# A change to a kernel

A Trainium2 kernel in raw Bass. Each change is traced through the code before it is run; then its result is given, and at the end why.

## The inputs

From the reference program:

~~~python
kernel_name = 'mk_seq_preln_d1_jaxref_r4_edf942'
_drawn_inputs = setup_inputs
def setup_inputs(seed: int=0):
    np.random.seed(seed)
    _w = jnp.asarray
    def _L0_attn_setup():
        import jax, jax.numpy as jnp
        import numpy as np
        import math
        B, S, D = (8, 512, 256)
        def _trunc_normal(key, shape, fan_in, fan_out):
            std = math.sqrt(2.0 / (fan_in + fan_out))
            return jax.random.truncated_normal(key, -3.0, 3.0, shape, jnp.float32) * std
        key = jax.random.key(seed)
        kx, kq, kk, kv, ko = jax.random.split(key, 5)
        return {'in_features': jax.random.normal(kx, (B, S, D), jnp.float32), 'Wq': _trunc_normal(kq, (D, D), D, D), 'Wk': _trunc_normal(kk, (D, D), D, D), 'Wv': _trunc_normal(kv, (D, D), D, D), 'Wo': _trunc_normal(ko, (D, D), D, D)}
    _L0_attn_in = _L0_attn_setup()
    def _L0_ffn_setup():
        import jax, jax.numpy as jnp
        import numpy as np
        E = 8
        D = 256
        H = 512
        TOP_K = 2
        key = jax.random.key(seed)
        k_x, k_g, k_w1, k_w2 = jax.random.split(key, 4)
        B, S = (4, 512)
        inp = {'input': jax.random.normal(k_x, (B, S, D), dtype=jnp.float32), 'Wg': jax.random.normal(k_g, (D, E), dtype=jnp.float32) * 0.02, 'W1': jax.random.normal(k_w1, (E, D, H), dtype=jnp.float32) * 0.02, 'b1': jnp.zeros((E, H), dtype=jnp.float32), 'W2': jax.random.normal(k_w2, (E, H, D), dtype=jnp.float32) * 0.02, 'b2': jnp.zeros((E, D), dtype=jnp.float32)}
        return inp
    _L0_ffn_in = _L0_ffn_setup()
    _d = {'L0_attn_in_features': _L0_attn_in['in_features'], 'L0_attn_Wq': _L0_attn_in['Wq'], 'L0_attn_Wk': _L0_attn_in['Wk'], 'L0_attn_Wv': _L0_attn_in['Wv'], 'L0_attn_Wo': _L0_attn_in['Wo'], 'L0_ffn_Wg': _L0_ffn_in['Wg'], 'L0_ffn_W1': _L0_ffn_in['W1'], 'L0_ffn_b1': _L0_ffn_in['b1'], 'L0_ffn_W2': _L0_ffn_in['W2'], 'L0_ffn_b2': _L0_ffn_in['b2']}
    _x0 = _d['L0_attn_in_features']
    _d['L0_attn_in_features'] = jax.random.normal(jax.random.fold_in(jax.random.key(seed), 1), (1, 4096, 256), dtype=_x0.dtype)
    del _x0
    return _d
def setup_inputs(seed=0):
    import zlib
    import numpy as np
    out = dict(_drawn_inputs(seed))
    spreads = {'L0_ffn_b1': (0.0, 0.365), 'L0_ffn_b2': (0.0, 0.1)}
    factors = {}
    for name, (base, spread) in spreads.items():
        noise = np.random.default_rng([zlib.crc32(name.encode()), seed]).standard_normal(out[name].shape)
        drawn = base * np.exp(spread * noise) if base else spread * noise
        out[name] = jnp.asarray(drawn.astype(out[name].dtype))
    for name, factor in factors.items():
        out[name] = (out[name] * factor).astype(out[name].dtype)
    return out
~~~

## The kernel

This version passes the check below. Parts that the changes do not touch are left out, as marked.

~~~python
from contextlib import ExitStack
import numpy as np
import concourse.bass as bass
from concourse import mybir
F32, F32R, I32, U32 = (mybir.dt.float32, mybir.dt.float32r, mybir.dt.int32, mybir.dt.uint32)
ALU, ACT, AX = mybir.AluOpType, mybir.ActivationFunctionType, mybir.AxisListType
BF16 = mybir.dt.bfloat16
P = 128
S, D, E, H = 4096, 256, 8, 512
DC, HC = D // P, H // P
NT = S // P
NP2 = NT // 2
SCALE = 1.0 / float(np.sqrt(D))
EPS = 1e-5
LOW = -3.0e38
REGION = S + P
ZERO_TILE = E * REGION
ROW = D + 4
C_TOK, C_E1, C_GD, C_G2 = D, D + 1, D + 2, D + 3
E_BITS = E.bit_length() - 1
FU = 8
FT = 2 * S // P + E - 1
TAB = 12
NA = 40
RA = NA // FU
assert NA <= 4 * (TAB + 1) - (E - 1) and NA % FU == 0
FR = FT // FU
REST = FT - FR * FU
FTP = (FR + 1) * FU
SPARE = FTP - 2 * S // P
OUT_ROWS = S + (1 + SPARE) * P
VW, VL, WW = D + E + 2, D + E, D + 2 * E
ORDER = (0, 1, 2) + tuple(range(NP2 - 1, 2, -1))
BIG = ORDER.index(NP2 - 1)
SEQ = (0, 1, 2, NP2 - 1) + tuple(range(3, NP2 - 1))
AT = {p: j for j, p in enumerate(SEQ)}
LEAD, SUB_AHEAD, EXP_AHEAD, LOW_AHEAD = 5, 3, 2, 1
SLOTS = 21
RING = SLOTS * 4 * P
UNITS = [(b, i) for b in ORDER for i in range(b + 1)]
PLACE = [k for k, b in enumerate(ORDER) for _ in range(b + 1)]
NU = len(UNITS)
def first(k):
    return PLACE.index(k)
def last(k):
    return first(k) + ORDER[k]
def pair_of(u):
    b, i = UNITS[u]
    return b if i == 0 else i - 1
def steps_of_units():
    products = []
    for u in range(NU):
        k = PLACE[u]
        if k <= BIG:
            products.append(max(last(k) + LEAD, products[-1] + 1 if products else 0))
        else:
            products.append(products[-1] + 1)
    scores = list(range(NU))
    for u in reversed(range(last(BIG) + 1, NU)):
        k = PLACE[u]
        scores[u] = products[first(k)] - LEAD - 1 - (last(k) - u)
        if u + 1 < NU:
            scores[u] = min(scores[u], scores[u + 1] - 1)
    assert all(a < b for a, b in zip(scores, scores[1:]))
    return scores, products
SC_STEP, PV_STEP = steps_of_units()
STEPS = PV_STEP[-1] + 1
# ... lines 68 to 76 stand in the diff
L_STEP = [s + 1 for s in OUT_STEP]
R_STEP = [s + 3 for s in OUT_STEP]
COPY_STEP = R_STEP[TAB] + 3
def ring_slots():
    free = [T_STEP[k] or 0 if k < NP2 else 0 if k < SLOTS - 2 else V_STEP[-1] for k in range(SLOTS)]
    holder, slot, held = [None] * SLOTS, [], []
    for u in range(NU):
        k = max(k for k in range(SLOTS) if free[k] <= SC_STEP[u] and (holder[k] is None or free[k] < SC_STEP[u]))
        slot.append(k)
        held.append(holder[k])
        holder[k], free[k] = u, PV_STEP[u]
    return slot, held, holder
SLOT, HELD, LAST_IN = ring_slots()
def products_until(byte0, byte1):
    size = 4 * 4 * P
    return max(LAST_IN[k] + 1 for k in range(byte0 // size, min((byte1 - 1) // size, SLOTS - 1) + 1))
W_LAST = [max(u for u in range(NU) if pair_of(u) // 2 == e) for e in range(E)]
W_ORDER = sorted(range(E), key=lambda e: W_LAST[e])
W1_STEP = [max(SC_STEP[W_LAST[e]], V_STEP[-1]) + 1 for e in W_ORDER]
W2_LOAD = [PV_STEP[W_LAST[e]] + 1 for e in W_ORDER]
W1_WAIT, W2_WAIT = 3, 4
W2_STEP = [s + W2_WAIT for s in W2_LOAD]
EARLY_W2 = E - 2
assert W1_STEP[-1] + W1_WAIT < END and W2_STEP[EARLY_W2 - 1] + 1 < END and R_STEP[-1] < END
LOAD_STEP = SC_STEP[-1] + 2
ROWS_STEP = STEPS - 4
CHOOSE_TURN, MASK_TURN, STATS_TURN, SCALE_TURN, RANK_TURN, NORM_TURN, SLOTS_TURN, SCATTER_TURN = 3, 2, 4, 4, 6, 7, 8, 9
TAB_TURN, TAB_PS_TURN, TAB_COPY_TURN = 9, 14, 15
def moe_block(nc, x, wq, wk, wv, wo, wg, w1, b1, w2, b2, out):
    xg = nc.dram_tensor("xg_rows", (ZERO_TILE + SPARE * P, ROW), F32, kind="Internal").ap()
    x_tiles = x[0].rearrange("(n p) d -> p n d", p=P)
    out_tiles = out.rearrange("(n p) d -> p n d", p=P)
    es = ExitStack()
    with es:
        def sb(name, shape, dt=F32, stack=es):
            return stack.enter_context(nc.sbuf_tensor(name, shape, dt))
        def sem(name):
            return es.enter_context(nc.semaphore(name))
        ident = sb("ident", [P, P])
        ones_e = sb("ones_e", [P, E])
        upper = sb("upper", [P, P], BF16)
        ones_h = sb("ones_h", [P, P], BF16)
        base_row = sb("base_row", [P, 2, E], BF16)
        causal = sb("causal", [P, P])
        half_neg = sb("half_neg", [P, 2])
        one_zero = sb("one_zero", [P, 2])
        iota_e = sb("iota_e", [P, E])
        tok_ids = sb("tok_ids", [P, NT], I32)
        wg_sb = sb("wg_sb", [P, DC, E])
        wg_c = sb("wg_c", [P, DC, E])
        wog = sb("wog", [P, DC, E])
        x_logit = sb("x_logit", [P, NT, E])
        logit = sb("logit", [P, 2, 2, E])
        pad_row = sb("pad_row", [P, ROW])
        tile_e = sb("tile_e", [P, FTP])
        tab_i = sb("tab_i", [P, 2, FTP], I32)
        tab_words = sb("tab_words", [P, FR + 1], I32)
        word_of = sb("word_of", [P, FR + 1], BF16)
        cnt = sb("cnt", [P, 4, E])
        full = sb("full", [P, 2, E])
        done = sb("done", [P, E + 1])
        past = sb("past", [P, 2, E])
        tab_c = sb("tab_c", [P, 4])
        tab_cb = sb("tab_cb", [P, 1], BF16)
        cnt_i = sb("cnt_i", [P, E], I32)
# ... lines 142 to 146 left out
        mv = sb("mv", [P, NP2, 2, 2])
        x_var = sb("x_var", [P, NP2, 2])
        x_rstd = sb("x_rstd", [P, NP2, 2])
        x_std = sb("x_std", [P, NP2, 2])
        x_bias = sb("x_bias", [P, NP2, 2])
# ... lines 152 to 183 left out
            ring_all = sb("ring", [P, RING + 4 * (WW - D)], F32, under)
        ring_lo_all = A("ring_lo", [P, RING + 4 * (WW - D)], F32R)
        ring, ring_lo = (r[:, 0:RING].rearrange("p (k n) -> p k n", n=4 * P) for r in (ring_all, ring_lo_all))
        p_hi = A("p_hi", [P, 2, 4 * P], F32R)
        max_all = A("max_all", [P, 2 * P])
        wb_0 = (SLOTS - 2) * 4 * P
# ... lines 190 to 219 left out
        ps = es.enter_context(nc.psum_tensor("ps", [P, 8, 512], F32))
        ps_s, ps_m, ps_o = ps[:, 0:2, :], ps[:, 2, :], ps[:, 3:5, 0:VW]
        ps_x, ps_v, ps_r = ps[:, 5, :], ps[:, 6:8, 0:WW], ps[:, 7, :]
# ... lines 223 to 232 left out
        x_loaded = [sem(f"x_loaded{j}") for j in range(NP2)]
        x_stats1, x_stats, x_eps, x_scaled, x_normed = map(
            sem, ("x_stats1", "x_stats", "x_eps", "x_scaled", "x_normed"))
        xt_ps, xt_hi_done, xt_done = map(sem, ("xt_ps", "xt_hi_done", "xt_done"))
        v_ps, v_hi_done, v_done = map(sem, ("v_ps", "v_hi_done", "v_done"))
        q_ps, q_hi_done, q_done = map(sem, ("q_ps", "q_hi_done", "q_done"))
        scores_ps, scores_saved, masked, max_chain, block_max_done = map(
            sem, ("scores_ps", "scores_saved", "masked", "max_chain", "block_max_done"))
# ... lines 241 to 268 left out
        def at_step(steps, s):
            return [n for n, at_s in enumerate(steps) if at_s == s]
# ... lines 271 to 299 left out
        def _(sp):
# ... lines 301 to 313 left out
            def load_w1(e):
                sp.wait_ge(scores_ps, W_LAST[e] + 1)
                sp.wait_ge(v_ps, NP2)
# ... lines 317 to 331 left out
            for j in range(2, NP2):
# ... lines 333 to 335 left out
            for s in range(END):
                for k in at_step(OUT_STEP, s):
                    store_x1(k)
                for n in at_step(W1_STEP, s):
                    load_w1(W_ORDER[n])
                for n in at_step(W2_LOAD, s):
                    load_w2(W_ORDER[n])
                if s == LOAD_STEP:
                    sp.wait_ge(scores_ps, NU)
                    sp.wait_ge(max_t_ps, NP2)
# ... lines 346 to 357 left out
                for k in at_step(R_STEP, s):
                    if k + 2 < NP2:
# ... lines 360 to 363 left out
            store_x1(NP2 - 1)
            for k in range(2):
                sp.wait_ge(x1_stored[k], 16 * NP2 // 2)
# ... lines 367 to 394 left out
        def _(pe):
# ... lines 396 to 404 left out
            x_bank, r_bank = [None], [None]
            def take(bank, free_at):
                if bank[0] is not None:
                    pe.wait_ge(*bank[0])
                bank[0] = free_at
            def transpose_x(j, dst):
                pe.wait_ge(x_normed, j + 1)
                for c in range(DC):
                    for a in range(2):
                        ins = nc.tensor.transpose(dst[:, c * 2 * P + a * P:c * 2 * P + (a + 1) * P],
                                                  x_at(j)[:, a, c * P:(c + 1) * P], ident[:])
                ins.then_inc(xt_ps, 1)
            def values(j):
                p = SEQ[j]
                pe.wait_ge(xt_done, j + 1)
                if j > 0:
                    pe.wait_ge(v_done, j)
                take(r_bank, (v_done, j + 1))
# ... lines 423 to 428 left out
            def queries(k):
                j = AT[ORDER[k]]
                pe.wait_ge(xt_done, j + 1)
                take(x_bank, (q_done, k + 1))
                for m in range(DC):
                    col = slice(m * P, (m + 1) * P)
                    ins = three(ps_x[:, m * 2 * P:(m + 1) * 2 * P],
# ... lines 436 to 438 left out
            def scores(u):
# ... lines 440 to 442 left out
                if k <= BIG:
                    pe.wait_ge(xt_done, AT[pair_of(u)] + 1)
# ... lines 445 to 454 left out
            def transpose_rows(t, u, early):
                pe.wait_ge(xf_loaded[u], 16 * (t // FU + 1) if isinstance(t, int) else 16 * early)
                if isinstance(t, int) and t == 0:
                    pe.wait_ge(max_all_done, NP2)
# ... lines 459 to 476 left out
            def weigh_values(u):
                (b, i), k = UNITS[u], PLACE[u]
                if k <= BIG:
# ... lines 480 to 498 left out
            def rank(b):
                pe.wait_ge(hot_ready, b + 1)
                take(r_bank, (slots_ready, b + 1))
# ... lines 502 to 504 left out
                nc.tensor.matmul(ps_rank, ones_h[:], flat(cums), start=False, stop=True).then_inc(rank_ps, 1)
            def count_rows(b):
                pe.wait_ge(hot_ready, b + 1)
                take(r_bank, None)
                nc.tensor.matmul(ps_count, ones_h[:], base_row[:, 0], start=True, stop=False)
                nc.tensor.matmul(ps_count, ones_h[:], cums[:, 1], start=False, stop=False)
                nc.tensor.matmul(ps_count, ones_h[:], mask[:, 1], start=False, stop=True).then_inc(counts_ps, 1)
            def spread_tables(n):
                pe.wait_ge(tab_c_ready, n + 1)
                take(r_bank, (tab_ready, n + 1))
                for k in range(3):
                    nc.tensor.transpose(ps_tab[:, k], tab_c[:, k:k + 1].to_broadcast([P, P]), ident[:])
                nc.tensor.matmul(ps_word, tab_cb[:].to_broadcast([P, P]), word_of[:], start=True, stop=True
                                 ).then_inc(tab_ps, 1)
            pe.wait_ge(consts_ready, 1)
            pe.wait_ge(wqk_loaded, 32)
            for ic in range(DC):
                for oc in range(DC):
                    ins = nc.tensor.matmul(ps_a[:, ic * D:(ic + 1) * D], raw[:, 0, oc, ic * P:(ic + 1) * P],
                                           raw[:, 1, oc, :], start=(oc == 0), stop=(oc == DC - 1))
            ins.then_inc(wstage_ps, 1)
            pe.wait_ge(wg_loaded, 16)
            for c in range(DC):
                ins = nc.tensor.matmul(ps_mean[:, 0:E], mean_of, wg_sb[:, c], start=c == 0, stop=c == DC - 1)
            ins.then_inc(wg_mean_ps, 1)
            pe.wait_ge(wvo_loaded, 32)
            for oc in range(DC):
                for cc in range(DC):
                    ins = nc.tensor.transpose(ps_wot[:, oc * D + cc * P:oc * D + (cc + 1) * P],
                                              raw[:, 3, cc, oc * P:(oc + 1) * P], ident[:])
            ins.then_inc(wstage_ps, 1)
            pe.wait_ge(wg_c_ready, 1)
            for oc in range(DC):
                for cc in range(DC):
                    ins = nc.tensor.matmul(ps_wog[:, oc * E:(oc + 1) * E], raw[:, 3, cc, oc * P:(oc + 1) * P],
                                           wg_c[:, cc], start=(cc == 0), stop=(cc == DC - 1))
            ins.then_inc(wog_ps, 1)
            transpose_x(0, ps_x)
            transpose_x(1, ps_r)
            pe.wait_ge(wstage_sb, 2)
            for dc in range(DC):
                for oc in range(DC):
                    ins = nc.tensor.matmul(ps_b[:, dc * D:(dc + 1) * D], raw[:, 2, oc, dc * P:(dc + 1) * P],
                                           wot[:, oc, :], start=(oc == 0), stop=(oc == DC - 1))
            pe.wait_ge(wog_ready, 1)
            for dc in range(DC):
                for oc in range(DC):
                    ins = nc.tensor.matmul(ps_wbg[:, dc * E:(dc + 1) * E], raw[:, 2, oc, dc * P:(dc + 1) * P],
                                           wog[:, oc], start=(oc == 0), stop=(oc == DC - 1))
            ins.then_inc(wstage_ps, 1)
            x_bank[0], r_bank[0] = (xt_done, 1), (xt_done, 2)
            queries(0)
            pe.wait_ge(wstage_sb, 3)
            values(0)
            queries(1)
            for s in range(END):
                for p in at_step(V_STEP, s):
# ... lines 562 to 570 stand in the diff
                    rank(b)
                if s == COPY_STEP:
                    spread_tables(0)
                if s in SC_AT:
                    scores(SC_AT[s])
                for k in at_step(MAX_STEP, s):
# ... lines 577 to 582 stand in the diff
                    transpose_rows(0, 0, 1)
                if s == ROWS_STEP + 2:
                    transpose_rows(1, 1, 1)
            def up(t, u, e):
                pe.wait_ge(fx_done, t + 1)
                if not (isinstance(t, int) and t < 2):
                    pe.wait_ge(h_done, t - 1)
                w = lambda m, c: m[:, c, bass.ds(e, 1), :].rearrange("p a n -> p (a n)")
                three(ps[:, u % 2, :], [((fx_hi[:, u % 2, c], fx_lo[:, u % 2, c]), (w(w1_hi, c), w(w1_lo, c)))
                                        for c in range(DC)]).then_inc(h_ps, 1)
            def down(t, u, e):
                pe.wait_ge(ht_done, t + 1)
                if not (isinstance(t, int) and t < 2):
                    pe.wait_ge(y_biased, t - 1)
                w = lambda m, c: m[:, bass.ds(e, 1), c * D:(c + 1) * D].rearrange("p a n -> p (a n)")
                three(f_y[:, u % 2], [((ht_hi[:, u % 2, c], ht_lo[:, u % 2, c]), (w(w2_hi, c), w(w2_lo, c)))
                                              for c in range(HC)]).then_inc(y_ps, 1)
            def transpose_h(t, u):
                pe.wait_ge(h_done, t + 1)
                if not (isinstance(t, int) and t < 2):
                    pe.wait_ge(ht_done, t - 1)
                for c in range(HC):
                    ins = nc.tensor.transpose(f_h[:, u % 2, c * P:(c + 1) * P], h_sb[:, u % 2, c * P:(c + 1) * P], ident[:])
                ins.then_inc(ht_ps, 1)
            pe.wait_ge(scores_saved, NU)
            pe.wait_ge(w1_done, E)
            def turn(t, u, r):
                up(t, u, expert(words, u))
                if not (isinstance(t, int) and t in (0, FT - 1)):
                    transpose_rows(t + 1, (u + 1) % FU, r + 1 if u < FU - 1 else r + 2)
                if isinstance(t, int) and t == RANK_TURN:
                    count_rows(NP2 - 1)
                    rank(NP2 - 1)
                if isinstance(t, int) and t == TAB_PS_TURN:
                    spread_tables(1)
                if not (isinstance(t, int) and t < 2):
                    if isinstance(t, int) and t == 2:
                        pe.wait_ge(w2_done, E)
                        pe.wait_ge(logit_ready, NP2)
                    down(t - 2, (u - 2) % FU, expert(words, u - 2))
                transpose_h(t, u)
            regs = word_registers(pe)
            load_word(pe, regs, 0)
            pe.reg_mov(regs[0], regs[1])
            words = next_words(pe, regs)
            load_word(pe, regs, 1)
            for u in range(FU):
                turn(u, u, 0)
            words = next_words(pe, regs)
            for u in range(FU):
                turn(FU + u, u, 1)
                if u == FU // 2:
                    load_word(pe, regs, 2)
            with pe.Fori(2, RA - 1) as r:
                words = next_words(pe, regs)
                for u in range(FU):
                    turn(r * FU + u, u, r)
# ... lines 640 to 654 left out
        def _(act):
            copy = nc.scalar.copy
            def normalise(j):
                act.wait_ge(x_scaled, j + 1)
                for a in range(2):
                    ins = nc.scalar.activation(x_at(j)[:, a], x_at(j)[:, a], ACT.Identity, bias=x_bias[:, j, a:a + 1],
                                               scale=x_rstd[:, j, a:a + 1])
                ins.then_inc(x_normed, 1)
            def xt_high(j, src):
                act.wait_ge(xt_ps, j + 1)
                copy(xt_hi[:, :, toks(j)], to3(src, 2 * P)).then_inc(xt_hi_done, 1)
# ... lines 666 to 671 left out
            def q_high(k):
                act.wait_ge(q_ps, k + 1)
                copy(q_hi[:, k % 2], to3(ps_x, 2 * P)).then_inc(q_hi_done, 1)
            def save_scores(u):
                act.wait_ge(scores_ps, u + 1)
                if HELD[u] is not None:
# ... lines 678 to 689 left out
                if u >= 2:
                    act.wait_ge(pv_done, u - 1)
                copy(p_hi[:, u % 2, 0:width(u)], slot(u)).then_inc(p_hi_done, 1)
            def x2_normalise(k):
                act.wait_ge(x1_scaled, k + 1)
                for a in range(2):
                    if k >= 2:
                        act.wait_ge(scattered[2 * (k % 2) + a], 32 * (k // 2))
                    nc.scalar.activation(rows[:, 2 * (k % 2) + a, 0:D], x1[:, k % 2, a], ACT.Identity,
                                         bias=x1_bias[:, a:a + 1], scale=x1_rstd[:, a:a + 1]).then_inc(x2_ready, 1)
            def gate_exp(k):
                act.wait_ge(gap_ready, k + 1)
                act.wait_ge(x1_scaled, k + 1)
                if k > 0:
                    act.wait_ge(row_ready, k)
                for a in range(2):
                    ins = nc.scalar.activation(ex[:, a:a + 1], top_gap[:, a:a + 1], ACT.Exp, scale=x1_rstd[:, a:a + 1])
                ins.then_inc(ex_ready, 1)
            def w1_high(e):
                act.wait_ge(w1_loaded[e], 16)
                copy(w1_hi[:, :, e], w1_lo[:, :, e].bitcast(F32)).then_inc(w1_hi_done, 1)
            def fx_high(t, u):
                act.wait_ge(fx_ps, t + 1)
                if not (isinstance(t, int) and t < 2):
                    act.wait_ge(h_ps, t - 1)
                copy(fx_hi[:, u % 2].rearrange("p c n -> p (c n)"), f_x).then_inc(fx_hi_done, 1)
            def w2_high(e):
                act.wait_ge(w2_loaded[e], 16)
                copy(w2_hi[:, e, 0:HC * D], w2_lo[:, e, 0:HC * D].bitcast(F32)).then_inc(w2_hi_done, 1)
            act.dma_start(wg_sb[:], wg.rearrange("(c p) e -> p c e", p=P)).then_inc(wg_loaded, 16)
            for j in range(2):
                act.dma_start(x_at(j), x_tiles[:, 2 * SEQ[j]:2 * SEQ[j] + 2, :]).then_inc(x_loaded[j], 16)
            normalise(0)
            normalise(1)
            act.wait_ge(wstage_ps, 1)
            copy(wa_hi[:].rearrange("p c n -> p (c n)"), ps_a).then_inc(wstage_hi, 1)
            act.wait_ge(wstage_ps, 2)
            copy(wot.rearrange("p c n -> p (c n)"), ps_wot).then_inc(wstage_sb, 1)
            act.wait_ge(wog_ps, 1)
            copy(wog[:].rearrange("p c e -> p (c e)"), ps_wog).then_inc(wog_ready, 1)
            xt_high(0, ps_x)
            xt_high(1, ps_r)
            act.wait_ge(wstage_ps, 3)
            copy(wb_hi[:, :, D:VL], to3(ps_wbg, E))
            copy(wb_hi[:, :, VL:WW], wg_c[:])
            copy(wb_hi[:, :, 0:D], to3(ps_b, D)).then_inc(wstage_hi, 1)
            act.wait_ge(consts_ready, 1)
            normalise(2)
            normalise(3)
            q_high(0)
            v_high(0)
            q_high(1)
            act.wait_ge(dump_ready, 16)
            act.wait_ge(digit_ready, 4)
            copy(v_hi[:, :, VL:VW], one_zero[:, None, :].to_broadcast([P, NT, 2]))
            for s in range(END):
                for j in at_step(V_STEP, s):
# ... lines 747 to 754 stand in the diff
                if u is not None:
# ... lines 756 to 770 stand in the diff
                    w2_high(W_ORDER[n])
                if s == ROWS_STEP:
                    fx_high(0, 0)
                if s == ROWS_STEP + 2:
                    fx_high(1, 1)
            def ht_high(t, u):
                act.wait_ge(ht_ps, t + 1)
                if not (isinstance(t, int) and t < 2):
                    act.wait_ge(y_ps, t - 1)
                nc.scalar.activation(ht_hi[:, u % 2].rearrange("p c n -> p (c n)"), f_h[:, u % 2], ACT.Relu
                                     ).then_inc(ht_hi_done, 1)
            def y_gated(t, u):
                act.wait_ge(y_biased, t + 1)
                act.wait_ge(gate_ready, t + 1)
                if not (isinstance(t, int) and t < FU):
                    act.wait_ge(adds_in_order, t - FU + 2)
                nc.scalar.activation(y_sb[:, u], y_b[:, u % 2], ACT.Copy, scale=gate[:, u:u + 1]).then_inc(y_done, 1)
            def turn(t, u):
                if not (isinstance(t, int) and t in (0, FT - 1)):
                    fx_high(t + 1, (u + 1) % FU)
                if isinstance(t, int) and 0 < t < 3:
                    w2_high(W_ORDER[E - 3 + t])
                if isinstance(t, int) and t == NORM_TURN:
                    x2_normalise(NP2 - 1)
                    gate_exp(NP2 - 1)
                ht_high(t, u)
                if not (isinstance(t, int) and t < 2):
                    y_gated(t - 2, (u - 2) % FU)
            for u in range(FU):
                turn(u, u)
            for u in range(FU):
                turn(FU + u, u)
            with act.Fori(2, FR) as r:
                for u in range(FU):
                    turn(r * FU + u, u)
            for u in range(REST):
                turn(FR * FU + u, u)
            for t in (FT - 2, FT - 1):
                y_gated(t, t % FU)
        @block.vector
        def _(dve):
            V = nc.vector
            def low(dst, src, high):
                return V.tensor_tensor(dst, src, high.bitcast(F32), ALU.subtract)
            def x_statistics(j):
                dve.wait_ge(x_loaded[j], 16)
                if j > 0:
                    dve.wait_ge(x_stats, j)
                for a in range(2):
                    V.bn_stats(stat[:, a], x_at(j)[:, a]).then_inc(x_stats1, 1)
                dve.wait_ge(x_stats1, 2 * j + 2)
                apart(dve)
                for a in range(2):
                    ins = V.bn_aggr(mv[:, j, a], stat[:, a])
                ins.then_inc(x_stats, 1)
            def xt_low(j, src):
                dve.wait_ge(xt_hi_done, j + 1)
                low(xt_lo[:, :, toks(j)], to3(src, 2 * P), xt_hi[:, :, toks(j)]).then_inc(xt_done, 1)
# ... lines 829 to 832 left out
            def q_low(k):
                dve.wait_ge(q_hi_done, k + 1)
                low(q_lo[:, k % 2], to3(ps_x, 2 * P), q_hi[:, k % 2]).then_inc(q_done, 1)
# ... lines 836 to 986 left out
                link(V.tensor_reduce(tab_c[:, 3:4], past[:, 0], AX.X, ALU.add))
                V.tensor_scalar(tab_c[:, 0:1], tab_c[:, 3:4], E - 1.0, None, ALU.min)
                link(V.tensor_scalar(tab_cb[:], tab_c[:, 3:4], E - 1.0, None, ALU.min))
            def second_rows():
                link(V.tensor_tensor(past[:, 1], past[:, 0], cnt[:, 2], ALU.mult))
                link(V.tensor_reduce(tab_c[:, 3:4], past[:, 1], AX.X, ALU.add))
                link(V.scalar_tensor_tensor(tab_c[:, 2:3], done[:, 0:1], float(P), tab_c[:, 3:4], ALU.mult, ALU.add))
                link(V.tensor_tensor(tab_c[:, 1:2], tab_c[:, 2:3], iota_p[:, 1:2], ALU.add))
                link(V.tensor_tensor(past[:, 1], past[:, 0], cnt[:, 3], ALU.mult))
                link(V.tensor_reduce(tab_c[:, 3:4], past[:, 1, 0:E - 1], AX.X, ALU.add))
                V.tensor_scalar(tab_c[:, 2:3], tab_c[:, 3:4], float(NA), None, ALU.add).then_inc(tab_c_ready, 1)
            def w1_low(n):
                e = W_ORDER[n]
                dve.wait_ge(w1_hi_done, n + 1)
                low(w1_lo[:, :, e], w1_lo[:, :, e].bitcast(F32), w1_hi[:, :, e]).then_inc(w1_done, 1)
            def fx_low(t, u):
                dve.wait_ge(fx_hi_done, t + 1)
                low(fx_lo[:, u % 2].rearrange("p c n -> p (c n)"), f_x,
                    fx_hi[:, u % 2].rearrange("p c n -> p (c n)")).then_inc(fx_done, 1)
            def w2_low(n):
                e = W_ORDER[n]
                dve.wait_ge(w2_hi_done, n + 1)
                low(w2_lo[:, e, 0:HC * D], w2_lo[:, e, 0:HC * D].bitcast(F32), w2_hi[:, e, 0:HC * D]).then_inc(w2_done, 1)
            x_statistics(0)
            x_statistics(1)
            dve.wait_ge(wg_loaded, 16)
            dve.wait_ge(wg_mean_ps, 1)
            V.tensor_tensor(wg_c[:], wg_sb[:], ps_mean[:, None, 0:E].to_broadcast([P, DC, E]), ALU.subtract
                            ).then_inc(wg_c_ready, 1)
            x_statistics(2)
            x_statistics(3)
            dve.wait_ge(wstage_hi, 1)
            low(wa_lo[:].rearrange("p c n -> p (c n)"), ps_a, wa_hi[:].rearrange("p c n -> p (c n)")
                ).then_inc(wstage_sb, 1)
            xt_low(0, ps_x)
            xt_low(1, ps_r)
            dve.wait_ge(wstage_hi, 2)
            low(wb_lo[:, :, D:VL], to3(ps_wbg, E), wb_hi[:, :, D:VL])
            low(wb_lo[:, :, VL:WW], wg_c[:], wb_hi[:, :, VL:WW])
            low(wb_lo[:, :, 0:D], to3(ps_b, D), wb_hi[:, :, 0:D]).then_inc(wstage_sb, 1)
            q_low(0)
            v_low(0)
            q_low(1)
            dve.wait_ge(consts_ready, 1)
            dve.wait_ge(digit_ready, 1)
            V.tensor_tensor(digit, digit, ident[:, 0:FTP].rearrange("p (r u) -> p r u", u=FU), ALU.mult
                            ).then_inc(digit_ready, 1)
            dve.wait_ge(digit_ready, 2)
            apart(dve)
            V.tensor_reduce(word_f, digit, AX.X, ALU.add).then_inc(digit_ready, 1)
            dve.wait_ge(digit_ready, 3)
            apart(dve)
            V.tensor_copy(word_of[:], word_f).then_inc(digit_ready, 1)
            for s in range(END):
                for b in at_step(OUT_STEP, s):
                    attention_out(b)
                    x1_statistics(b)
                for p in at_step(V_STEP, s):
# ... lines 1045 to 1052 stand in the diff
                    slots(b)
                    if b == TAB:
                        first_table()
                if s == COPY_STEP:
                    copy_tables(0)
                for k in at_step(MAX_STEP, s):
                    max_of_queries(k)
                u = unit_ahead(s, LOW_AHEAD)
                if u is not None:
                    p_low(u)
                u = unit_ahead(s, SUB_AHEAD)
                if u is not None:
# ... lines 1065 to 1073 stand in the diff
                    w2_low(n)
                if s == ROWS_STEP:
                    fx_low(0, 0)
                if s == ROWS_STEP + 2:
                    fx_low(1, 1)
            def add_b1(t, u, e):
                dve.wait_ge(h_ps, t + 1)
                if not (isinstance(t, int) and t < 2):
                    dve.wait_ge(ht_ps, t - 1)
                V.tensor_tensor(h_sb[:, u % 2], ps[:, u % 2, :],
                                b1_sb[:, bass.ds(e, 1), :].rearrange("p a n -> p (a n)"), ALU.add).then_inc(h_done, 1)
            def ht_low(t, u):
                dve.wait_ge(ht_hi_done, t + 1)
                V.scalar_tensor_tensor(ht_lo[:, u % 2].rearrange("p c n -> p (c n)"), f_h[:, u % 2], 0.0,
                                       ht_hi[:, u % 2].rearrange("p c n -> p (c n)").bitcast(F32), ALU.max,
                                       ALU.subtract).then_inc(ht_done, 1)
            def add_b2(t, u, e):
                dve.wait_ge(y_ps, t + 1)
                if not (isinstance(t, int) and t < 2):
                    dve.wait_ge(y_done, t - 1)
                V.tensor_tensor(y_b[:, u % 2], f_y[:, u % 2],
                                b2_sb[:, bass.ds(e, 1), :].rearrange("p a n -> p (a n)"), ALU.add).then_inc(y_biased, 1)
            def gate_first(t, u, r):
                dve.wait_ge(xf_loaded[u], 16 * (r + 1))
                V.scalar_tensor_tensor(gsel[:, u:u + 1], xf[:, u, C_E1:C_E1 + 1], tile_e[:, bass.ds(t, 1)],
                                       xf[:, u, C_GD:C_GD + 1], ALU.is_equal, ALU.mult).then_inc(gate_chain, 1)
            def gate_second(t, u):
                dve.wait_ge(gate_chain, t + 1)
                if not (isinstance(t, int) and t < FU):
                    dve.wait_ge(y_done, t - FU + 1)
                V.tensor_tensor(gate[:, u:u + 1], gsel[:, u:u + 1], xf[:, u, C_G2:C_G2 + 1], ALU.add
                                ).then_inc(gate_ready, 1)
            attention_out(NP2 - 1)
            dve.wait_ge(fb_loaded, 32)
            def turn(t, u, r):
                gate_first(t, u, r)
                add_b1(t, u, expert(words, u))
                gate_second(t, u)
                if not (isinstance(t, int) and t in (0, FT - 1)):
                    fx_low(t + 1, (u + 1) % FU)
                if isinstance(t, int) and 0 < t < 3:
                    w2_low(E - 3 + t)
                if isinstance(t, int) and t == CHOOSE_TURN:
                    choose(NP2 - 1)
                if isinstance(t, int) and t == STATS_TURN:
                    x1_statistics(NP2 - 1)
                if isinstance(t, int) and t == SLOTS_TURN:
                    slots(NP2 - 1)
                if isinstance(t, int) and t == TAB_TURN:
                    second_tiles()
                if isinstance(t, int) and t == TAB_TURN + 1:
                    second_ends()
                if isinstance(t, int) and t == TAB_TURN + 2:
                    second_experts()
                if isinstance(t, int) and t == TAB_TURN + 3:
                    second_rows()
                if isinstance(t, int) and t == TAB_COPY_TURN:
# ... lines 1131 to 1165 left out
        def _(pool):
# ... lines 1167 to 1195 left out
            def x_scale(p):
                pool.wait_ge(x_stats, p + 1)
                apart(pool)
                G.tensor_scalar(x_var[:, p], mv[:, p, :, 1], EPS, None, ALU.add)
                G.tensor_scalar(x_bias[:, p], mv[:, p, :, 0], -1.0, None, ALU.mult).then_inc(x_eps, 1)
                pool.wait_ge(x_eps, 2 * p + 1)
                G.tensor_tensor(x_rstd[:, p], x_var[:, p], half_neg[:], ALU.pow).then_inc(x_eps, 1)
                pool.wait_ge(x_eps, 2 * p + 2)
                G.tensor_tensor(x_std[:, p], x_var[:, p], x_rstd[:, p], ALU.mult)
                G.tensor_tensor(x_bias[:, p], x_bias[:, p], x_rstd[:, p], ALU.mult).then_inc(x_scaled, 1)
            x_scale(0)
            x_scale(1)
            x_scale(2)
            x_scale(3)
# ... lines 1210 to 1214 left out
            link(G.iota(pad_row[:, C_TOK:C_TOK + 1].bitcast(I32), pattern=[[1, 1]], base=S, channel_multiplier=1))
            for k in range(2):
                link(G.tensor_scalar(base_row[0:1, k], iota_e[0:1, :], float(REGION), None, ALU.mult))
            for u in range(FU):
                ins = G.memset(digit[:, :, u:u + 1], float(E ** u))
            ins.then_inc(digit_ready, 1)
            link(G.memset(spare, 0.0))
            link(G.iota(spare[:, :, C_TOK:C_TOK + 1].bitcast(I32), pattern=[[P, SPARE], [0, 1]], base=S + P, channel_multiplier=1))
            pool.dma_start(xg[ZERO_TILE:ZERO_TILE + SPARE * P, :].rearrange("(n p) d -> p n d", p=P), spare
                           ).then_inc(dump_ready, 16)
            def x1_scale(b):
                pool.wait_ge(x1_stats, b + 1)
                if b > 0:
                    pool.wait_ge(x2_ready, 2 * b)
                apart(pool)
                G.tensor_scalar(x1_var[:], mv2[:, :, 1], EPS, None, ALU.add)
                G.tensor_scalar(x1_bias[:], mv2[:, :, 0], -1.0, None, ALU.mult).then_inc(x1_eps, 1)
                pool.wait_ge(x1_eps, 2 * b + 1)
                G.tensor_tensor(x1_rstd[:], x1_var[:], half_neg[:], ALU.pow).then_inc(x1_eps, 1)
                pool.wait_ge(x1_eps, 2 * b + 2)
                G.tensor_tensor(x1_bias[:], x1_bias[:], x1_rstd[:], ALU.mult).then_inc(x1_scaled, 1)
            def masks(b):
                pool.wait_ge(top_ready, b + 1)
                if b > 0:
                    pool.wait_ge(rank_ps, b)
                apart(pool)
                G.tensor_tensor(cums[:, 0], cums[:, 1], mask[:, 1], ALU.add).then_inc(hot_chain, 1)
                pool.wait_ge(hot_chain, 2 * b + 1)
                G.tensor_tensor(mask[:], hot[:, :, 0], hot[:, :, 1], ALU.add).then_inc(hot_chain, 1)
                pool.wait_ge(hot_chain, 2 * b + 2)
                apart(pool)
                G.tensor_tensor(cums[:, 1], cums[:, 0], mask[:, 0], ALU.add).then_inc(hot_ready, 1)
            def prepare_rows(b):
                pool.wait_ge(slots_ready, b + 1)
                pool.wait_ge(x2_ready, 2 * b + 2)
                apart(pool)
                pair = rows[:, 2 * (b % 2):2 * (b % 2) + 2]
                G.tensor_tensor(pair[:, :, C_G2:C_G2 + 1], ex[:, :, None], den[:, 1, :, None], ALU.mult
                                ).then_inc(row_chain, 1)
                G.tensor_copy(pair[:, :, C_E1:C_E1 + 1], top_f[:, :, 0:1])
                G.tensor_copy(slot_i[:, 2 * (b % 2):2 * (b % 2) + 2], slot_f[:])
                G.tensor_copy(pair[:, :, C_TOK:C_TOK + 1].bitcast(I32),
                              tok_ids[:, 2 * ORDER[b]:2 * ORDER[b] + 2, None])
                pool.wait_ge(row_chain, b + 1)
                apart(pool)
                G.tensor_scalar(pair[:, :, C_GD:C_GD + 1], pair[:, :, C_G2:C_G2 + 1], -2.0, 1.0, ALU.mult, ALU.add
                                ).then_inc(row_ready, 1)
            def scatter(b):
                pool.wait_ge(row_ready, b + 1)
                apart(pool)
                for k in range(2):
                    j = 2 * (b % 2) + k
                    for c in range(2):
                        G.indirect_dma_start(out=xg, out_offset=bass.IndirectOffsetOnAxis(ap=slot_i[:, j, c:c + 1].bitcast(U32), axis=0),
                                             in_=rows[:, j, :], in_offset=None).then_inc(scattered[j], 16)
            for s in range(END):
                for b in at_step(OUT_STEP, s):
# ... lines 1272 to 1280 stand in the diff
            pool.wait_ge(tab_ready, 1)
            def add_rows(t, u):
                before = pool.value_load(fence[0:1, bass.ds(t, 1)], min_val=0, max_val=FT)
                pool.wait_ge(y_done, t + 1)
                pool.wait_ge(adds_in_order, before + 1)
                apart(pool)
                G.indirect_dma_start(out=out, out_offset=bass.IndirectOffsetOnAxis(ap=xf[:, u, C_TOK:C_TOK + 1].bitcast(U32), axis=0),
                                     in_=y_sb[:, u], in_offset=None, compute_op=ALU.add).then_inc(added[u], 16)
            for t in range(2 * FU):
                if t == MASK_TURN:
                    masks(NP2 - 1)
                if t == SCALE_TURN:
                    x1_scale(NP2 - 1)
                if t == SCATTER_TURN:
                    prepare_rows(NP2 - 1)
                    scatter(NP2 - 1)
                add_rows(t, t % FU)
            with pool.Fori(2, RA) as r:
                for u in range(FU):
                    add_rows(r * FU + u, u)
            pool.wait_ge(tab_ready, 2)
            with pool.Fori(RA, FR) as r:
                for u in range(FU):
                    add_rows(r * FU + u, u)
            for u in range(REST):
                add_rows(FR * FU + u, u)
_INS = ["L0_attn_in_features", "L0_attn_Wq", "L0_attn_Wk", "L0_attn_Wv", "L0_attn_Wo", "L0_ffn_Wg", "L0_ffn_W1",
        "L0_ffn_b1", "L0_ffn_W2", "L0_ffn_b2"]
def kernel(**inputs):
    import numpy as _np
    import concourse.bacc as _bacc
    from concourse import mybir as _mybir
    from concourse.bass_utils import run_bass_kernel_spmd as _run
    nc = _bacc.Bacc("TRN2", target_bir_lowering=False, num_devices=1)
    arrays, args = {}, []
    for name in _INS:
        a = _np.ascontiguousarray(inputs[name])
        arrays[f"in_{name}"] = a
        args.append(nc.dram_tensor(f"in_{name}", a.shape, _mybir.dt.from_np(a.dtype), kind="ExternalInput").ap())
    args.append(nc.dram_tensor("out_0", (OUT_ROWS, D), _mybir.dt.float32, kind="ExternalOutput").ap())
    moe_block(nc, *args)
    r = _run(nc, [arrays], core_ids=[0])
    return r.results[0]["out_0"][:S].reshape(1, S, D)
~~~

## The check

Each version is built for the chip and then run in the instruction-level simulator with its race detector on. The run must end, and the outputs must be finite and agree with the reference within bounds. A version can fail by a data race, a semaphore race, a deadlock, NaN or inf, wrong values, a read of memory that it has not written, or a refusal by the build. The simulator fills memory that was never written with NaN and refuses most reads of bytes that still belong to an earlier tile.

## Change 1, to the kernel above

~~~diff
--- before.py
+++ after.py
@@ -68,9 +68,10 @@
 END = STEPS
 PV_AT = {s: u for u, s in enumerate(PV_STEP)}
 SC_AT = {s: u for u, s in enumerate(SC_STEP)}
-T_STEP = [None, None, 0, 2] + [p + 5 for p in range(3, NP2 - 1)]
-V_STEP = [None, 1, 3, 7, 10, 11, 12, 13, 14, 15, 16, 17, 18, 20, 22, 24]
-Q_STEP = [None, None, 2, 4, 21] + [SC_STEP[first(k - 1)] + 1 for k in range(BIG + 2, NP2)]
+T_STEP = [None, None, 0, 3] + [p + 5 for p in range(3, NP2 - 1)]
+V_STEP = [None, 1, 3, 6, 9, 11, 12, 14, 15, 16, 18, 19, 20, 21, 22, 24]
+X_STEP = [None] * 4 + [s - 5 for s in T_STEP[4:]]
+Q_STEP = [None, None, 2, 5, 21] + [SC_STEP[first(k - 1)] + 1 for k in range(BIG + 2, NP2)]
 MAX_STEP = [PV_STEP[first(k)] - 4 for k in range(NP2)]
 OUT_STEP = [PV_STEP[last(k)] + 1 for k in range(NP2 - 1)]
 X2_STEP = [s + 1 for s in OUT_STEP]
@@ -562,9 +563,6 @@
                     values(p)
                 for p in at_step(Q_STEP, s):
                     queries(p)
-                for p in at_step(T_STEP, s):
-                    take(x_bank, (xt_done, p + 1))
-                    transpose_x(p, ps_x)
                 for b in at_step(R_STEP, s):
                     if b == TAB:
                         count_rows(b)
@@ -577,6 +575,9 @@
                     transpose_max(k)
                 for k in at_step(MAX_STEP, s - 1):
                     spread_max(k)
+                for j in at_step(T_STEP, s):
+                    take(x_bank, (xt_done, j + 1))
+                    transpose_x(j, ps_x)
                 if s in PV_AT:
                     weigh_values(PV_AT[s])
                 if s == ROWS_STEP:
@@ -747,8 +748,6 @@
                     v_high(j)
                 for k in at_step(Q_STEP, s):
                     q_high(k)
-                for j in at_step(T_STEP, s):
-                    xt_high(j, ps_x)
                 for k in at_step(MAX_STEP, s - 1):
                     save_max(k)
                 u = unit_ahead(s, LOW_AHEAD)
@@ -756,15 +755,16 @@
                     p_high(u)
                 if s in SC_AT:
                     save_scores(SC_AT[s])
+                for j in at_step(T_STEP, s):
+                    xt_high(j, ps_x)
                 u = unit_ahead(s, EXP_AHEAD)
                 if u is not None:
                     exps(u)
                 for b in at_step(X2_STEP, s):
                     x2_normalise(b)
                     gate_exp(b)
-                for j in at_step(T_STEP, s + 1):
-                    if j > 3:
-                        normalise(j)
+                for j in at_step(X_STEP, s - 3):
+                    normalise(j)
                 for n in at_step(W1_STEP, s - W1_WAIT):
                     w1_high(W_ORDER[n])
                 for n in at_step(W2_STEP[:EARLY_W2], s):
@@ -1045,8 +1045,6 @@
                     v_low(p)
                 for p in at_step(Q_STEP, s):
                     q_low(p)
-                for p in at_step(T_STEP, s):
-                    xt_low(p, ps_x)
                 for b in at_step(L_STEP, s):
                     choose(b)
                 for b in at_step(R_STEP, s):
@@ -1065,9 +1063,10 @@
                     shift(u)
                 if s in SC_AT:
                     running_max(SC_AT[s])
-                for j in at_step(T_STEP, s + 2):
-                    if j > 3:
-                        x_statistics(j)
+                for j in at_step(T_STEP, s):
+                    xt_low(j, ps_x)
+                for j in at_step(X_STEP, s):
+                    x_statistics(j)
                 for n in at_step(W1_STEP, s - W1_WAIT):
                     w1_low(n)
                 for n in at_step(W2_STEP[:EARLY_W2], s - 1):
@@ -1272,9 +1271,8 @@
                     x1_scale(b)
                 for b in at_step(L_STEP, s):
                     masks(b)
-                for j in at_step(T_STEP, s + 2):
-                    if j > 3:
-                        x_scale(j)
+                for j in at_step(X_STEP, s):
+                    x_scale(j)
                 for b in at_step(R_STEP, s):
                     prepare_rows(b)
                     scatter(b)
~~~

### Trace

1. Diff hunks, in order.
 - Schedule: `T_STEP[3]` 2→3, new `V_STEP`, new `X_STEP` (T−5 for j≥4), `Q_STEP[3]` 4→5. `ring_slots` reads `T_STEP` and `V_STEP[-1]`, and its text is unchanged.
 - PE: `take(x_bank…)`/`transpose_x` moves from before `scores` to after the `spread_max` calls and before `weigh_values`. Touches `x_at(j)`, `ps_x` (bank 5), `xt_ps`, `x_normed`.
 - ACT: `xt_high(j, ps_x)` moves from before `save_scores` to after it. Touches `ps_x`, `xt_hi`, `xt_ps`, `xt_hi_done`.
 - ACT: `normalise(j)` moves from T−1 to `X_STEP`+3 = T−2. Touches `x_at(j)`, `x_scaled`, `x_normed`.
 - DVE: `xt_low` moves to after `running_max`; `x_statistics` moves from T−2 to T−5.
 - Pool: `x_scale` moves from T−2 to T−5.

2. Basic numbers. `ORDER` = 0,1,2,15,14,…,3, so BIG = 3. Units: u0 (b=0), u1–2 (b=1), u3–5 (b=2), u6–21 (b=15), u22 onwards (b=14). `SC_STEP[u]` = u for u ≤ 36. `PV_STEP` = 5, 7, 8, 10, 11, 12, then u+20 from u6. `T_STEP` = None, None, 0, 3, 8, 9, …, 19, so `T_STEP[j]` = j+4 for j ≥ 4. `X_STEP` = 3, …, 14.

3. Are the transposes still early enough for scores? Through BIG, `scores(u)` waits `xt_done ≥ AT[pair_of(u)] + 1`. u3 at step 3 needs j=2, transposed at step 0. u6 at step 6 needs pair 15, j=3, transposed at 3. u10 at step 10 needs pair 3, j=4, transposed at 8. u21 at step 21 needs j=15, transposed at 19. Every transpose is in an earlier step, so no cycle arises.

4. Values and queries. `values(j)` waits `xt_done ≥ j+1`. V against T: j=2 3/0, j=3 6/3, j=4 9/8, j=5 11/9, j=9 16/13, j=15 24/19. All are later. `v_done` requires increasing steps, and the list increases. The first k=3 product is at step 26, after 24; u3's product is at step 10, with `values(2)` at 3. `queries(3)` at step 5 needs `xt_done ≥ 4`, from step 3. These hold.

5. `ps_x` hand-over. The printed users run T(2) at 0, Q(2) at 2, T(3) at 3, Q(3) at 5, T(4) at 8, …, T(15) at 19, Q(4) at 21. No printed T and Q share a step in this stretch. ACT and DVE take them in the same order, and `take` makes PE wait on the preceding reader's `xt_done` or `q_done`. The banks used by `transpose_max` and `spread_max` are left out.

6. Normalising chain for j=4: `x_statistics(4)` and `x_scale(4)` at step 3, `normalise(4)` at step 6, transpose at 8. For j=15: 14, 17, 19. `x_scale` waits `x_stats ≥ p+1`; `normalise` waits `x_scaled ≥ j+1`; `transpose_x` waits `x_normed ≥ j+1`. Indices 0–3 are handled in the preamble, matching the four None entries. DVE's `x_statistics` waits `x_loaded[j]` at 16, so early placement only stalls. The chain is ordered.

7. Memory under the ring. `free = [T_STEP[k] or 0 if k < NP2 …]` says slot k<16 becomes usable at the transpose of x pair k, and a slot is 4·P = 512 words, exactly the two 256-word rows of `x_at(k)`. The definition of `x_at` is left out, but the only purpose of that expression is that slot k overlies `x_at(k)`. Acceptance for a slot with no holder is `free[k] <= SC_STEP[u]`: equality is allowed. Does same-step reuse still hold after the move?

8. Run `ring_slots`.
 - u0 step 0 → 18 (free 5); u1 → 17 (free 7); u2 → 16 (free 8).
 - u3 step 3: candidates 0, 1, 2, 3, since `T_STEP[3]` = 3 ≤ 3. It takes slot 3, holder None, so `HELD[3]` is None.
 - u4 → 2; u5: slot 18 has free 5, not < 5, so → 1; u6 → 18; u7 → 0; u8 → 17; u9 → 16.
 - u10 step 10: slots 4, 5, 6 have free 8, 9, 10. It takes 6, with `T_STEP[6]` = 10 and `HELD` None.
 - u11 → 7 at 11, and so on to u19 → 15 at 19, all in equal steps.

9. Order before the change at step 10: PE ran `transpose_x(6)` then `scores(10)`; ACT ran `xt_high(6)`, which waits `xt_ps ≥ 7`, then `save_scores(10)`. Both the PE order and that ACT wait put the reads of `x_at(6)` ahead of the write into slot 6.

10. Order after the change at step 3. PE: `scores(3)`, increment `scores_ps` to 4, later `take(x_bank, (xt_done, 4))` and `transpose_x(3, ps_x)` reading `x_at(3)`. ACT: `save_scores(3)` runs `act.wait_ge(scores_ps, u + 1)`, satisfied at 4; `if HELD[u] is not None:` is false; it writes slot 3. Only then comes `xt_high(3)` with its `xt_ps ≥ 4` wait. ACT's earlier wait on `xt_ps` was for j=2, value 3. So the write into slot 3 can go while PE is still reading `x_at(3)`, or before. The same pattern repeats at step 10 (slot 6) through step 19 (slot 15).

11. Can another printed wait close it? `normalise(3)` precedes on ACT itself, which does not order the save behind PE's reads. PE waits `x_normed ≥ 4`, already met in the preamble, so it does not hold PE behind or ahead of the save. The Trainium skill's architecture page states that engines run in parallel and synchronise only through semaphores, and that unsynchronised access to the same memory is a hazard. The rest of `save_scores` is left out; a wait on `xt_ps` there would close this, but the old order made such a wait redundant and none is visible.

12. The remaining moves. DVE's `xt_low` after `running_max` only delays `xt_done`, and PE's next need of it is in a later step. With the transpose of j issued after `scores(s)`, `scores(s+1)` needs at most the j of the step before last, so no deadlock appears. Operands are unchanged, so legality is untouched.

13. Weighing. No cycle, missing producer or illegal operand was found. The fault is the ring slot taken in the same step as its x pair's transpose: `save_scores(3)` against `transpose_x(3)`, then u10–u19 against x pairs 6–15. If overwritten data were consumed, values would also be wrong, but the unordered pair would be reported first. The reservation is the hidden `x_at` definition and hidden tail of `save_scores`. The forecast is a data race in SBUF.

Verdict before the run: it fails with a data race (chance of passing: 14 in 100).

### Result

The version failed with a data race.

~~~text
RaceCondition: Single-core race (core 0)
WRITE(ring) without proper synchronization with prior op READ(ring) which is PE instruction #161, but this WRITE is only synchronized with PE instructions through #158.
Prior Instruction I-1390 :  PE Matmult wait:S[x_normed]>=4 out=[dt.float32@ps_set+2560:[[4096, 128], [1, 128]]] in=[dt.float32@ident_set:[[128, 128], [1, 128]], dt.float32@ring_set+1536:[[10816, 128], [1, 128]]] start_tensor_calc=True stop_tensor_calc=True is_transpose=True tile_size=(128, 128) tile_position=(0, 0) 
Current Instruction I-9651 : ACT TensorCopy wait:S[scores_ps]>=4 out=[dt.float32@ring_set+1536:[[10816, 128], [1, 384]]] in=[dt.float32@ps_set+512:[[4096, 128], [1, 384]]]  update:S[scores_saved]++1
~~~

## Trying a fix

Step 10 found it: READ(ring) is `transpose_x(3)` in PE, I-1390; WRITE(ring) is `save_scores(3)` in ACT, I-9651, after `scores_ps` reaches 4 only. The save needs the pair's `xt_ps` count. Waiting inside `save_scores` covers slots 6 to 15 and leaves the slot allocation unchanged.

~~~diff
--- before.py
+++ after.py
@@ -676,4 +676,6 @@
             def save_scores(u):
                 act.wait_ge(scores_ps, u + 1)
+                if HELD[u] is None and SLOT[u] < NP2:
+                    act.wait_ge(xt_ps, SLOT[u] + 1)
                 if HELD[u] is not None:
                     act.wait_ge(pv_done, HELD[u] + 1)
~~~

Each first write into slot k below 16 now follows the transposes that read x pair k, since `xt_ps` reaches k + 1 only then. The new risk is a deadlock: PE must reach `transpose_x` in that step without the save. Its printed predecessors need only earlier work, and `weigh_values` comes later. The bodies of the maximum routines are left out, and a race hidden behind the first remains possible. Chance of passing: 85 in 100.

The patched version passed the check.

The pass confirms that waiting on `xt_ps` before the save removes the race without a deadlock in the simulator; the patched version was not run on a chip. The patch cures the fault and keeps the change's schedule. It gives up the overlap of a save with its own x pair's transposes in steps 3 and 10 to 19. `ring_slots` was another place to mend, by refusing equality with `T_STEP`. No run tested the moved hunks singly.

## Why change 1 failed

The deciding rule, from the Trainium skill's architecture page, is that engines synchronise only through semaphores. Before the change, equality in `ring_slots` was safe: PE transposed before scoring, and ACT waited on `xt_ps` in `xt_high` before saving. A chip could overwrite x before the transpose reads it (not run).

The trace in hindsight. Steps 8 to 10 decided it and hold. A recount agrees, including u10 to u19 on slots 6 to 15 in equal steps. Step 7 inferred the left-out `x_at`, and step 11 left the hidden part of `save_scores` open; the message settles both for slot 3. The later pairs are likely by the same arithmetic, but the message does not name them. The patched version keeps those equal steps and orders each save after its pair's transposes by a wait.

To carry over. When a change moves a reader past another operation within one schedule step, recheck any slot allocator that allows reuse in that same step. Run it by hand and ask which wait still covers the old reader.
